# A change to a kernel

A Trainium2 kernel in Tile. Each change is traced through the code before it is run; then its result is given, and at the end why.

## The inputs

From the reference program:

~~~python
kernel_name = 'mk_sandwich_d1_jaxref_r4_4ece8e'
~~~

The reference program's inputs, by name, type and shape:

~~~text
L0_attn_x: float32 [16, 512, 256]
L0_attn_in_proj_w: float32 [1288, 256]
L0_attn_conv_w: float32 [768, 4]
L0_attn_conv_b: float32 [768]
L0_attn_dt_bias: float32 [8]
L0_attn_A_log: float32 [8]
L0_attn_D: float32 [8]
L0_attn_norm_w: float32 [512]
L0_attn_out_proj_w: float32 [256, 512]
L0_ffn_W1: float32 [1024, 256]
L0_ffn_b1: float32 [1024]
L0_ffn_W2: float32 [256, 1024]
L0_ffn_b2: float32 [256]
~~~

## The kernel

This version passes the check below.

~~~python
from contextlib import ExitStack
import concourse.bass as bass
import concourse.tile as tile
from concourse import mybir
from concourse.masks import make_identity
from concourse._compat import with_exitstack
F32 = mybir.dt.float32
BF16 = mybir.dt.bfloat16
AF = mybir.ActivationFunctionType
ALU = mybir.AluOpType
AX = mybir.AxisListType
PSUM = bass.MemoryType.PSUM
P = 128
L = 512
NC = L // P
DM = 256
DI = 512
NST = 128
NH = 8
HD = 64
CONV = DI + 2 * NST
NCV = CONV // P
DPROJ = 2 * DI + 2 * NST + NH
ZD = DI + NH
ZH = ZD // 2
FF = 1024
NF = FF // P
EPS = 1e-5
ATANH = [1.0 / k for k in (17, 15, 13, 11, 9, 7, 5, 3)]
@with_exitstack
def mamba_ffn_kernel(
    ctx: ExitStack,
    tc: tile.TileContext,
    x: bass.AP,
    w_in: bass.AP,
    conv_w: bass.AP,
    conv_b: bass.AP,
    dt_bias: bass.AP,
    a_log: bass.AP,
    d_skip: bass.AP,
    norm_w: bass.AP,
    w_out: bass.AP,
    w1: bass.AP,
    b1: bass.AP,
    w2: bass.AP,
    b2: bass.AP,
    out: bass.AP,
):
    nc = tc.nc
    NB = x.shape[0]
    const = ctx.enter_context(tc.tile_pool(name="const", bufs=1))
    io = ctx.enter_context(tc.tile_pool(name="io", bufs=3))
    sa = ctx.enter_context(tc.tile_pool(name="sa", bufs=2))
    three = ctx.enter_context(tc.tile_pool(name="three", bufs=3))
    one = ctx.enter_context(tc.tile_pool(name="one", bufs=1))
    big = ctx.enter_context(tc.tile_pool(name="big", bufs=4))
    sb = ctx.enter_context(tc.tile_pool(name="sb", bufs=2))
    small = ctx.enter_context(tc.tile_pool(name="small", bufs=3))
    dram = ctx.enter_context(tc.tile_pool(name="dram", bufs=2, space=bass.MemoryType.DRAM))
    ps_a = ctx.enter_context(tc.tile_pool(name="ps_a", bufs=4, space=PSUM))
    ps_tr = ctx.enter_context(tc.tile_pool(name="ps_tr", bufs=2, space=PSUM))
    ps_c = ctx.enter_context(tc.tile_pool(name="ps_c", bufs=2, space=PSUM))
    xin = {}
    def load_x(b):
        xt = io.tile([P, NC, DM], F32, tag="xin", name=f"xin_{b}")
        nc.sync.dma_start(xt, x[b].rearrange("(c p) d -> p c d", p=P))
        xin[b] = xt
    load_x(0)
    ident = const.tile([P, P], F32)
    make_identity(nc, ident)
    ones = const.tile([P, P], F32)
    nc.gpsimd.memset(ones, 1.0)
    incl = const.tile([P, P], F32)
    nc.gpsimd.affine_select(
        out=incl, in_=ones, compare_op=ALU.is_ge, fill=0.0, base=0,
        pattern=[[1, P]], channel_multiplier=-1,
    )
    after = const.tile([P, P], F32)
    nc.gpsimd.affine_select(
        out=after, in_=ones, compare_op=ALU.is_gt, fill=0.0, base=0,
        pattern=[[-1, P]], channel_multiplier=1,
    )
    rhs_e = const.tile([P, NC, NH, P], BF16)
    lhs_e = const.tile([P, NC, P], BF16)
    def exponent_constants():
        nc.gpsimd.affine_select(
            out=rhs_e[:, 0], in_=rhs_e[:, 0], compare_op=ALU.is_ge, fill=-1e30, base=126,
            pattern=[[0, NH], [1, P]], channel_multiplier=-2,
        )
        yield 1.0
        for j in range(3):
            nc.gpsimd.affine_select(
                out=rhs_e[:, 0], in_=rhs_e[:, 0], compare_op=ALU.not_equal, fill=-1.0, base=-j,
                pattern=[[-3, NH], [0, P]], channel_multiplier=1,
            )
            yield 1.0
        for j in range(2):
            nc.gpsimd.affine_select(
                out=lhs_e, in_=lhs_e, compare_op=ALU.not_equal, fill=1.0, base=126 - j,
                pattern=[[0, NC], [1, P]], channel_multiplier=-2,
            )
            yield 1.0
        nc.gpsimd.memset(lhs_e[0:27], 1.0)
        for c in range(1, NC):
            nc.gpsimd.tensor_copy(rhs_e[:, c], rhs_e[:, 0])
            yield 1.0
    mhalf = const.tile([P, NC], F32)
    nc.gpsimd.memset(mhalf, -0.5)
    win_sb = const.tile([P, 2, DPROJ], F32)
    win_v = w_in.rearrange("(k p) n -> p k n", p=P)
    nc.sync.dma_start(win_sb[:, :, ZD:], win_v[:, :, DI : DI + CONV])
    cw_sb = const.tile([P, NCV, 4], F32)
    nc.scalar.dma_start(cw_sb, conv_w)
    cb_sb = const.tile([P, NCV], F32)
    nc.scalar.dma_start(cb_sb, conv_b)
    nc.sync.dma_start(win_sb[:, :, 0 : ZH - NH], win_v[:, :, 0 : ZH - NH])
    nc.sync.dma_start(win_sb[:, :, ZH - NH : ZH], win_v[:, :, DI + CONV :])
    nc.sync.dma_start(win_sb[:, :, ZH:ZD], win_v[:, :, ZH - NH : DI])
    for b in range(1, min(3, NB)):
        load_x(b)
    dtb = const.tile([P, NH], F32)
    nc.scalar.dma_start(dtb, dt_bias.partition_broadcast(P))
    alog = const.tile([P, NH], F32)
    nc.scalar.dma_start(alog, a_log.partition_broadcast(P))
    dsk = const.tile([P, NH], F32)
    nc.scalar.dma_start(dsk, d_skip.partition_broadcast(P))
    nw_sb = const.tile([P, DI // P], F32)
    nc.scalar.dma_start(nw_sb, norm_w)
    b1_sb = const.tile([P, NF], F32)
    nc.scalar.dma_start(b1_sb, b1)
    b2_sb = const.tile([P, DM], F32)
    nc.scalar.dma_start(b2_sb, b2.partition_broadcast(P))
    wo_sb = const.tile([P, DI // P, DM], F32)
    nc.sync.dma_start(wo_sb, w_out.rearrange("(k p) n -> p k n", p=P))
    w1_in = one.tile([P, NF, L], F32, tag="hT", name="w1_in")
    w1_sb = w1_in[:, 0 : 2 * FF // L, :].rearrange("p f t -> p (f t)").rearrange(
        "p (k n) -> p k n", k=2
    )
    nc.sync.dma_start(w1_sb, w1.rearrange("(k p) n -> p k n", p=P))
    w1_bf = const.tile([P, 2, FF], BF16)
    w2_sb = const.tile([P, NF, DM], F32)
    nc.sync.dma_start(w2_sb, w2.rearrange("(k p) n -> p k n", p=P))
    negA = const.tile([P, NH], F32)
    nc.scalar.activation(negA, alog, AF.Exp)
    nc.vector.tensor_scalar_mul(negA, negA, -1.0)
    def fold_norm():
        for k in range(DI // P):
            nc.vector.tensor_scalar_mul(wo_sb[:, k, :], wo_sb[:, k, :], nw_sb[:, k : k + 1])
    def ternary(w, low, dst, n):
        part = small.tile([P, 1], F32, tag="tpart", name=f"tpart_{n}")
        nc.vector.tensor_reduce(part, w, AX.XY, ALU.add, apply_absolute_value=True)
        yield 1.0
        tot = ps_tr.tile([P, 512], F32, tag="tr", name=f"ttot_{n}")
        nc.tensor.matmul(tot[:, 0:1], ones, part, start=True, stop=True)
        half = small.tile([P, 1], F32, tag="thalf", name=f"thalf_{n}")
        nc.vector.tensor_scalar(half, tot[:, 0:1], 1.0 / (DM * FF), 1e-8, ALU.mult, ALU.max)
        nc.vector.tensor_scalar_mul(half, half, 0.5)
        nhalf = small.tile([P, 1], F32, tag="tnhalf", name=f"tnhalf_{n}")
        nc.vector.tensor_scalar_mul(nhalf, half, -1.0)
        yield 1.0
        flat, to = w.rearrange("p k n -> p (k n)"), dst.rearrange("p k n -> p (k n)")
        for j in range(4):
            at = slice(j * 512, (j + 1) * 512)
            nc.vector.tensor_scalar(low[:, j, :], flat[:, at], nhalf, None, ALU.is_lt)
            nc.vector.scalar_tensor_tensor(
                to[:, at], flat[:, at], half, low[:, j, :], ALU.is_gt, ALU.subtract
            )
            yield 1.0
    def weights():
        fold_norm()
        yield 1.0
        yield from ternary(w1_sb, w1_in[:, 4:8, :], w1_bf, 1)
        yield from ternary(w2_sb, w1_in[:, 0:4, :], w2_sb, 2)
    class Norm:
        def __init__(self, src, name):
            self.src = src
            self.st = small.tile([P, NC, 6], F32, tag="st", name=f"st_{name}")
            self.mv = small.tile([P, NC, 2], F32, tag="mv", name=f"mv_{name}")
            self.rs = small.tile([P, NC], F32, tag="rs", name=f"rs_{name}")
        def stats(self, *chunks):
            for c in chunks:
                nc.vector.bn_stats(self.st[:, c, :], self.src[:, c, :])
                nc.vector.bn_aggr(self.mv[:, c, :], self.st[:, c, :])
        def scale(self, lo, hi):
            nc.vector.tensor_scalar_add(self.rs[:, lo:hi], self.mv[:, lo:hi, 1], EPS)
            nc.gpsimd.tensor_tensor(
                self.rs[:, lo:hi], self.rs[:, lo:hi], mhalf[:, lo:hi], ALU.pow
            )
        def apply(self, dst, *chunks):
            for c in chunks:
                nc.vector.tensor_scalar(
                    dst[:, c, :], self.src[:, c, :], self.mv[:, c, 0:1], self.rs[:, c : c + 1],
                    ALU.subtract, ALU.mult,
                )
    def transposed(dst, src, name):
        for k in range(2):
            pt = ps_tr.tile([P, 512], F32, tag="tr", name=f"pt_{name}_{k}")
            for c in range(NC):
                nc.tensor.transpose(
                    pt[:, c * P : (c + 1) * P], src[:, c, k * P : (k + 1) * P], ident
                )
            nc.scalar.copy(dst[:, k, :], pt)
    def heads(t):
        return t.rearrange("p (h d) -> p h d", h=NH)
    def stage_a(b):
        x1, x1T = normed.pop(b)
        xbc = sa.tile([P, NCV, L], F32, tag="xbc", name=f"xbc_{b}")
        zs = three.tile([P, NC, DI], F32, tag="zs", name=f"zs_{b}")
        dt = sa.tile([P, NC, NH], F32, tag="dt", name=f"dt_{b}")
        seqs[b] = dict(x1=x1, dt=dt, xbc=xbc, zs=zs)
        late = []
        halves = [(m, q) for m in range(NC) for q in range(2)]
        for m in range(NCV):
            pm = ps_a.tile([P, L], F32, tag="a", name=f"pm_{b}_{m}")
            for k in range(2):
                nc.tensor.matmul(
                    pm, win_sb[:, k, ZD + m * P : ZD + (m + 1) * P], x1T[:, k, :],
                    start=(k == 0), stop=(k == 1),
                )
            cv = sb.tile([P, L], F32, tag="cv", name=f"cv_{b}_{m}", bufs=3)
            nc.scalar.activation(cv, pm, AF.Copy, scale=cw_sb[:, m, 3:4])
            for j in range(1, 4):
                nc.vector.scalar_tensor_tensor(
                    cv[:, j:], pm[:, 0 : L - j], cw_sb[:, m, 3 - j : 4 - j], cv[:, j:],
                    ALU.mult, ALU.add,
                )
            while late:
                late.pop()()
            yield 1.7
            for zm, q in [halves.pop(0) for _ in range(1 + (m % 3 == 0))]:
                pz = ps_a.tile([P, L], F32, tag="a", name=f"pz_{b}_{zm}_{q}")
                for k in range(2):
                    nc.tensor.matmul(
                        pz[:, 0:ZH], x1T[:, k, zm * P : (zm + 1) * P],
                        win_sb[:, k, q * ZH : (q + 1) * ZH],
                        start=(k == 0), stop=(k == 1),
                    )
                if q == 0:
                    nc.scalar.activation(zs[:, zm, 0 : ZH - NH], pz[:, 0 : ZH - NH], AF.Silu)
                    nc.scalar.copy(dt[:, zm, :], pz[:, ZH - NH : ZH])
                else:
                    nc.scalar.activation(zs[:, zm, ZH - NH :], pz[:, 0:ZH], AF.Silu)
                yield 0.87
            if m == NCV - 1:
                neg = small.tile([P, NC * NH], F32, tag="sp_n", name=f"sp_n_{b}")
                df = dt.rearrange("p c h -> p (c h)")
                nc.vector.tensor_tensor(
                    dt, dt, dtb.unsqueeze(1).to_broadcast([P, NC, NH]), ALU.add
                )
                nc.vector.scalar_tensor_tensor(neg, df, -1.0, df, ALU.mult, ALU.min)
                nc.vector.tensor_scalar_min(neg, neg, -1e-7)
                sil = small.tile([P, NC * NH], F32, tag="sp_s", name=f"sp_s_{b}")
                seqs[b].update(neg=neg, sil=sil)
                late.append(lambda: nc.scalar.activation(sil, neg, AF.Silu))
            late.append(
                lambda m=m, cv=cv: nc.scalar.activation(
                    xbc[:, m, :], cv, AF.Silu, bias=cb_sb[:, m : m + 1]
                )
            )
        while late:
            late.pop(0)()
    def stage_a0(b):
        norm = Norm(xin[b], f"a{b}")
        norm.stats(0, 1)
        yield 0.2
        norm.stats(2, 3)
        norm.scale(0, NC)
        yield 0.2
        rs = norm.rs
        off = small.tile([P, NC], F32, tag="off", name=f"off_{b}")
        nc.vector.scalar_tensor_tensor(off, norm.mv[:, :, 0], -1.0, rs, ALU.mult, ALU.mult)
        yield 0.2
        x1 = three.tile([P, NC, DM], F32, tag="x1", name=f"x1_{b}")
        for c in range(NC):
            nc.scalar.activation(
                x1[:, c, :], xin[b][:, c, :], AF.Identity,
                bias=off[:, c : c + 1], scale=rs[:, c : c + 1],
            )
        yield 0.4
        x1T = one.tile([P, 2, L], F32, tag="x1T", name=f"x1T_{b}")
        transposed(x1T, x1, f"a{b}")
        normed[b] = x1, x1T
        yield 0.9
    def stage_a2(b):
        W = NC * NH
        dt, neg, sil = seqs[b]["dt"], seqs[b].pop("neg"), seqs[b].pop("sil")
        df = dt.rearrange("p c h -> p (c h)")
        z = small.tile([P, W], F32, tag="sp_z", name=f"sp_z_{b}")
        nc.vector.scalar_tensor_tensor(z, neg, 2.0, sil, ALU.mult, ALU.subtract)
        nc.vector.reciprocal(z, z)
        nc.vector.tensor_mul(z, z, sil)
        e = small.tile([P, W], F32, tag="sp_e", name=f"sp_e_{b}")
        nc.vector.tensor_mul(e, z, z)
        acc = small.tile([P, W], F32, tag="sp_a", name=f"sp_a_{b}")
        nc.vector.tensor_scalar_mul(acc, e, ATANH[0])
        for k in ATANH[1:]:
            nc.vector.scalar_tensor_tensor(acc, acc, k, e, ALU.add, ALU.mult)
        nc.vector.scalar_tensor_tensor(acc, acc, 1.0, z, ALU.add, ALU.mult)
        nc.vector.tensor_scalar_max(df, df, 0.0)
        nc.vector.scalar_tensor_tensor(df, acc, 2.0, df, ALU.mult, ALU.add)
        a = small.tile([P, NC, NH], F32, tag="a", name=f"a_{b}")
        nc.vector.tensor_tensor(a, dt, negA.unsqueeze(1).to_broadcast([P, NC, NH]), ALU.mult)
        yield 0.5
        sums_of(b, a)
        yield 0.5
    def stage_b0(b):
        s = seqs[b]
        s["dec"] = small.tile([P, 3, NC, NH], F32, tag="dec", name=f"dec_{b}")
        nc.scalar.activation(
            s["dec"].rearrange("p i c h -> p (i c h)"), s["sums"].rearrange("p i w -> p (i w)"),
            AF.Exp,
        )
        yield 0.1
    def sums_of(b, a):
        W = NC * NH
        af = a.rearrange("p c h -> p (c h)")
        pd = ps_tr.tile([P, 512], F32, tag="tr", name=f"pd_{b}")
        for i, tri in enumerate((incl, after, ones)):
            nc.tensor.matmul(pd[:, i * W : (i + 1) * W], tri, af, start=True, stop=True)
        nc.tensor.matmul(pd[0:W, 3 * W : 3 * W + P], af, incl, start=True, stop=True)
        sums = small.tile([P, 3, W], F32, tag="sums", name=f"sums_{b}")
        nc.vector.tensor_copy(sums.rearrange("p i w -> p (i w)"), pd[:, 0 : 3 * W])
        cum = pd[0:W, 3 * W : 3 * W + P]
        cp = small.tile([W, 3, P], BF16, tag="cp", name=f"cp_{b}", bufs=1)
        rest = small.tile([W, P], F32, tag="cr", name=f"cr_{b}", bufs=1)
        nc.vector.tensor_copy(cp[:, 0, :], cum)
        nc.vector.tensor_sub(rest, cum, cp[:, 0, :])
        nc.vector.tensor_copy(cp[:, 1, :], rest)
        nc.vector.tensor_sub(cp[:, 2, :], rest, cp[:, 1, :])
        away = dram.tile([NC, NH, 3, P], BF16, tag="away", name=f"away_{b}")
        nc.sync.dma_start(away.rearrange("c h j t -> (c h) j t"), cp)
        nc.sync.dma_start(
            lhs_e[0:24], away.rearrange("c h j t -> (h j) c t")
        )
        nc.sync.dma_start(
            rhs_e[24:27].rearrange("j c h t -> j (c h) t"),
            away.rearrange("c h j t -> j (c h) t"),
        )
        seqs[b]["sums"] = sums
    def stage_b1(b, lo, hi):
        mts = seqs[b].setdefault("mts", [])
        for c in range(lo, hi):
            n = f"{b}_{c}"
            mt = big.tile([P, NH, P], F32, tag="mt", name=f"mt_{n}")
            for q in range(2):
                hs = slice(4 * q, 4 * q + 4)
                pe = ps_a.tile([P, 512], F32, tag="a", name=f"pe_{n}_{q}")
                nc.tensor.matmul(
                    pe, lhs_e[:, c, :], rhs_e[:, c, hs, :].rearrange("p h t -> p (h t)"),
                    start=True, stop=True,
                )
                nc.scalar.activation(mt[:, hs, :].rearrange("p h t -> p (h t)"), pe, AF.Exp)
                yield 0.25
            mts.append(mt)
    def stage_b2(b):
        s = seqs[b]
        dt, xbc, zs, dec, mts = s["dt"], s["xbc"], s["zs"], s["dec"], s["mts"]
        def over_d(t):
            return t.unsqueeze(2).to_broadcast([P, NH, HD])
        ss = small.tile([P, NC], F32, tag="ss", name=f"ss_{b}")
        def prepare(c):
            n = f"{b}_{c}"
            tok = slice(c * P, (c + 1) * P)
            px = ps_a.tile([P, 512], F32, tag="a", name=f"px_{n}")
            for m in range(4):
                nc.tensor.transpose(px[:, m * P : (m + 1) * P], xbc[:, m, tok], ident)
            xdt = sb.tile([P, DI], F32, tag="xdt", name=f"xdt_{n}")
            nc.vector.tensor_tensor(heads(xdt), heads(px), over_d(dt[:, c, :]), ALU.mult)
            xd = sb.tile([P, DI], F32, tag="xd", name=f"xd_{n}")
            nc.vector.tensor_tensor(heads(xd), heads(px), over_d(dsk), ALU.mult)
            pg = ps_tr.tile([P, 512], F32, tag="tr", name=f"pg_{n}")
            nc.tensor.matmul(pg[:, 0:P], xbc[:, 4, tok], xbc[:, 5, tok], start=True, stop=True)
            nc.tensor.transpose(pg[:, P : 2 * P], xbc[:, 4, tok], ident)
            cbt = sb.tile([P, P], F32, tag="cbt", name=f"cbt_{n}")
            nc.vector.tensor_tensor(cbt, pg[:, 0:P], incl, ALU.mult)
            bT = xend = None
            if c < NC - 1:
                bT = sb.tile([P, P], F32, tag="bT", name=f"bT_{n}")
                nc.vector.tensor_copy(bT, pg[:, P : 2 * P])
                xend = sb.tile([P, DI], F32, tag="xend", name=f"xend_{n}")
                nc.gpsimd.tensor_tensor(
                    heads(xend), heads(xdt), over_d(dec[:, 1, c, :]), ALU.mult
                )
            nc.vector.scalar_tensor_tensor(
                mts[c], mts[c], 1.0, cbt.unsqueeze(1).to_broadcast([P, NH, P]), ALU.min, ALU.mult
            )
            return xdt, xd, bT, xend
        state = None
        ready = prepare(0)
        yield 0.8
        ready_1 = prepare(1)
        yield 0.8
        for c in range(NC):
            n = f"{b}_{c}"
            tok = slice(c * P, (c + 1) * P)
            xdt, xd, bT, xend = ready
            if c < NC - 1:
                pst = ps_a.tile([P, DI], F32, tag="a", name=f"pst_{n}")
                nc.tensor.matmul(pst, bT, xend, start=True, stop=True)
                nstate = sb.tile([P, DI], F32, tag="state", name=f"state_{n}")
                if c == 0:
                    nc.vector.tensor_copy(nstate, pst)
                else:
                    nc.gpsimd.tensor_tensor(
                        heads(nstate), heads(state), over_d(dec[:, 2, c, :]), ALU.mult
                    )
                    nc.vector.tensor_tensor(nstate, pst, nstate, ALU.add)
                yield 0.9
            py = ps_a.tile([P, DI], F32, tag="a", name=f"py_{n}")
            for h in range(NH):
                nc.tensor.matmul(
                    py[:, h * HD : (h + 1) * HD], mts[c][:, h, :], xdt[:, h * HD : (h + 1) * HD],
                    start=True, stop=True,
                )
            y = sb.tile([P, DI], F32, tag="yt", name=f"y_{n}")
            nc.vector.tensor_tensor(y, py, xd, ALU.add)
            yield 1.7
            ready = ready_1
            if c + 2 < NC:
                ready_1 = prepare(c + 2)
                yield 0.8
            if c > 0:
                pi = ps_a.tile([P, DI], F32, tag="a", name=f"pi_{n}")
                nc.tensor.matmul(pi, xbc[:, 5, tok], state, start=True, stop=True)
                yi = one.tile([P, DI], F32, tag="yi", name=f"yi_{n}")
                nc.vector.tensor_tensor(heads(yi), heads(pi), over_d(dec[:, 0, c, :]), ALU.mult)
                nc.vector.tensor_tensor(y, y, yi, ALU.add)
            nc.gpsimd.tensor_tensor(zs[:, c, :], y, zs[:, c, :], ALU.mult)
            if c < NC - 1:
                nc.scalar.activation(y, zs[:, c, :], AF.Square, accum_out=ss[:, c : c + 1])
                state = nstate
            if c > 0:
                yield 0.9
        def close(y=y):
            nc.scalar.activation(y, zs[:, NC - 1, :], AF.Square, accum_out=ss[:, NC - 1 :])
            s["rms"] = small.tile([P, NC], F32, tag="rms", name=f"rms_{b}")
            nc.vector.tensor_scalar(s["rms"], ss, 1.0 / DI, EPS, ALU.mult, ALU.add)
            nc.gpsimd.tensor_tensor(s["rms"], s["rms"], mhalf, ALU.pow)
        s["close"] = close
    def stage_c1(b):
        s = seqs[b]
        g, x1 = s["zs"], s["x1"]
        att = one.tile([P, NC, DM], F32, tag="att", name=f"att_{b}")
        gTs = {}
        def turned(c):
            pt = ps_tr.tile([P, 512], F32, tag="tr", name=f"pgt_{b}_{c}")
            for k in range(4):
                nc.tensor.transpose(
                    pt[:, k * P : (k + 1) * P], g[:, c, k * P : (k + 1) * P], ident
                )
            gTs[c] = sb.tile([P, 4, P], F32, tag="gT", name=f"gT_{b}_{c}")
            nc.scalar.copy(gTs[c].rearrange("p k t -> p (k t)"), pt)
        turned(0)
        yield 0.45
        turned(1)
        yield 0.45
        s.pop("close")()
        rms = s["rms"]
        x2 = one.tile([P, NC, DM], F32, tag="x2", name=f"x2_{b}")
        x3 = one.tile([P, NC, DM], F32, tag="att", name=f"x3_{b}")
        norm_c, norm_f = Norm(att, f"c{b}"), Norm(x2, f"f{b}")
        def second_stream(lo, hi):
            norm_c.apply(x2, *range(lo, hi))
            nc.gpsimd.tensor_tensor(x2[:, lo:hi], x2[:, lo:hi], xin[b][:, lo:hi], ALU.add)
        def third_stream(lo, hi):
            norm_f.stats(*range(lo, hi))
            norm_f.scale(lo, hi)
        for c in range(NC):
            gT = gTs.pop(c)
            po = ps_c.tile([P, L], F32, tag="c", name=f"po_{b}_{c}")
            for k in range(4):
                nc.tensor.matmul(
                    po[:, 0:DM], gT[:, k, :], wo_sb[:, k, :], start=(k == 0), stop=(k == 3)
                )
            nc.vector.scalar_tensor_tensor(
                att[:, c, :], po[:, 0:DM], rms[:, c : c + 1], x1[:, c, :], ALU.mult, ALU.add
            )
            norm_c.stats(c)
            if c % 2 == 1:
                norm_c.scale(c - 1, c + 1)
            if c == 2:
                second_stream(0, 2)
            if c == 3:
                third_stream(0, 2)
            yield 1.7
            if c + 2 < NC:
                turned(c + 2)
                yield 0.45
        second_stream(2, 4)
        if b + 3 < NB:
            load_x(b + 3)
        norm_f.apply(x3, 0, 1)
        yield 2.0
        third_stream(2, 4)
        yield 2.0
        norm_f.apply(x3, 2, 3)
        yield 1.6
        rests = one.tile([P, 2, L], F32, tag="o", name=f"rests_{b}")
        x3p = one.tile([P, 3, 2, L], BF16, tag="x3p", name=f"x3p_{b}")
        for k in range(2):
            pt = ps_tr.tile([P, 512], F32, tag="tr", name=f"pt_f{b}_{k}")
            for c in range(NC):
                nc.tensor.transpose(
                    pt[:, c * P : (c + 1) * P], x3[:, c, k * P : (k + 1) * P], ident
                )
            nc.scalar.copy(x3p[:, 0, k, :], pt)
            nc.vector.tensor_sub(rests[:, k, :], pt, x3p[:, 0, k, :])
            yield 0.45
        for k in range(2):
            nc.scalar.copy(x3p[:, 1, k, :], rests[:, k, :])
            nc.gpsimd.tensor_sub(x3p[:, 2, k, :], rests[:, k, :], x3p[:, 1, k, :])
        s.update(x2=x2, x3p=x3p)
    def stage_c2(b):
        s = seqs.pop(b)
        x2, x3p = s["x2"], s["x3p"]
        hT = one.tile([P, NF, L], F32, tag="hT", name=f"hT_{b}")
        def passes(ph, f, lo, hi):
            for j in range(lo, hi):
                for k in range(2):
                    nc.tensor.matmul(
                        ph, w1_bf[:, k, f * P : (f + 1) * P], x3p[:, j, k, :],
                        start=(j == 0 and k == 0), stop=(j == 2 and k == 1),
                    )
        def bent(ph, f):
            nc.scalar.activation(hT[:, f, :], ph, AF.Gelu, bias=b1_sb[:, f : f + 1])
        phs = [ps_c.tile([P, L], F32, tag="c", name=f"ph_{b}_{f}") for f in range(2)]
        for f in range(2):
            passes(phs[f], f, 0, 2)
            yield 0.86
        for f in range(2):
            passes(phs[f], f, 2, 3)
            bent(phs[f], f)
            yield 0.44
        for f in range(2, NF):
            ph = ps_c.tile([P, L], F32, tag="c", name=f"ph_{b}_{f}")
            passes(ph, f, 0, 3)
            bent(ph, f)
            yield 1.3
        o = one.tile([P, NC, DM], F32, tag="o", name=f"o_{b}")
        norm_o = Norm(o, f"o{b}")
        def finish(lo, hi):
            norm_o.apply(o, *range(lo, hi))
            nc.gpsimd.tensor_tensor(o[:, lo:hi], o[:, lo:hi], x2[:, lo:hi], ALU.add)
            nc.sync.dma_start(
                out[b].rearrange("(c p) d -> p c d", p=P)[:, lo:hi], o[:, lo:hi]
            )
        for c in range(NC):
            pf = ps_c.tile([P, L], F32, tag="c", name=f"pf_{b}_{c}")
            for f in range(NF):
                nc.tensor.matmul(
                    pf[:, 0:DM], hT[:, f, c * P : (c + 1) * P], w2_sb[:, f, :],
                    start=(f == 0), stop=(f == NF - 1),
                )
                if f % 2 == 1 and f < NF - 1:
                    yield 0.86
            nc.vector.tensor_tensor(o[:, c, :], pf[:, 0:DM], b2_sb, ALU.add)
            norm_o.stats(c)
            if c % 2 == 1:
                norm_o.scale(c - 1, c + 1)
            if c == 2:
                finish(0, 2)
            yield 0.86
        endings.append(lambda: finish(2, 4))
    def chain(*stages):
        for st in stages:
            yield from st
    def interleave(*streams):
        live = [[g, w, lo, hi, 0.0] for g, w, lo, hi in streams]
        while live:
            at = [lo + (hi - lo) * done / w for _, w, lo, hi, done in live]
            i = at.index(min(at))
            step = next(live[i][0], None)
            if step is None:
                live.pop(i)
            else:
                live[i][4] += step
    def ending():
        while endings:
            endings.pop()()
        yield 0.1
    seqs = {}
    normed = {}
    endings = []
    A0_WORK, A_WORK, A2_WORK, B1_WORK, B2_WORK = 1.9, 17.2, 1.0, 1.0, 15.5
    C1_WORK, C2_WORK = 15.8, 24.2
    ordered = {
        mybir.EngineType.PE, mybir.EngineType.Activation, mybir.EngineType.Pool,
        mybir.EngineType.DVE,
    }
    with tc.manual_schedule(engines=ordered):
        nc.vector.memset(rhs_e[:, 0], 0.0)
        nc.vector.memset(lhs_e, 0.0)
        interleave(
            (chain(stage_a0(0), stage_a(0)), A0_WORK + A_WORK, 0.0, 1.0),
            (exponent_constants(), 9.0, 0.15, 0.9),
            *([(stage_a0(1), A0_WORK, 0.6, 1.0)] if NB > 1 else []),
        )
        interleave(
            (chain(stage_a2(0), stage_b0(0)), A2_WORK + 0.1, 0.0, 0.3),
            *([(stage_a(1), A_WORK, 0.0, 1.0)] if NB > 1 else []),
            (stage_b1(0, 0, 2), B1_WORK, 0.6, 0.95),
        )
        for i in range(NB + 1):
            first, second = [(ending(), 0.1, 0.08, 0.1)], []
            if i < NB:
                first.append((stage_b1(i, 2, NC), B1_WORK, 0.0, 0.2))
            if 0 < i < NB - 1:
                first.append((stage_a(i + 1), A_WORK, 0.0, 1.0))
            if i > 0:
                first.append((stage_c1(i - 1), C1_WORK, 0.0, 0.95))
                second.append((stage_c2(i - 1), C2_WORK, 0.04, 1.0))
            else:
                second.append((weights(), 13.0, 0.0, 0.9))
            if i < NB:
                second.append((stage_b2(i), B2_WORK, 0.0, 0.9))
            if i + 1 < NB:
                second.append((stage_a2(i + 1), A2_WORK, 0.15, 0.5))
                second.append((stage_b0(i + 1), 0.1, 0.6, 0.61))
                second.append((stage_b1(i + 1, 0, 2), B1_WORK, 0.75, 0.95))
            if i + 2 < NB:
                second.append((stage_a0(i + 2), A0_WORK, 0.5, 0.95))
            interleave(*first)
            interleave(*second)
        for _ in ending():
            pass
def kernel(
    L0_attn_x, L0_attn_in_proj_w, L0_attn_conv_w, L0_attn_conv_b, L0_attn_dt_bias, L0_attn_A_log,
    L0_attn_D, L0_attn_norm_w, L0_attn_out_proj_w, L0_ffn_W1, L0_ffn_b1, L0_ffn_W2, L0_ffn_b2,
):
    import numpy as np
    import concourse.bacc as bacc
    from concourse.bass_utils import run_bass_kernel_spmd
    def columns(v):
        return np.asarray(v).reshape(-1, P).T
    laid_out = {
        "x": L0_attn_x,
        "w_in": np.asarray(L0_attn_in_proj_w).T,
        "conv_w": np.asarray(L0_attn_conv_w).reshape(NCV, P, 4).transpose(1, 0, 2),
        "conv_b": columns(L0_attn_conv_b),
        "dt_bias": L0_attn_dt_bias,
        "a_log": L0_attn_A_log,
        "d_skip": L0_attn_D,
        "norm_w": columns(L0_attn_norm_w),
        "w_out": np.asarray(L0_attn_out_proj_w).T,
        "w1": np.asarray(L0_ffn_W1).T,
        "b1": columns(L0_ffn_b1),
        "w2": np.asarray(L0_ffn_W2).T,
        "b2": L0_ffn_b2,
    }
    nc = bacc.Bacc("TRN2", target_bir_lowering=False, num_devices=1)
    arrays, args = {}, []
    for name, v in laid_out.items():
        v = np.ascontiguousarray(v)
        arrays[f"in_{name}"] = v
        args.append(
            nc.dram_tensor(f"in_{name}", v.shape, mybir.dt.from_np(v.dtype), kind="ExternalInput").ap()
        )
    shape = arrays["in_x"].shape
    args.append(nc.dram_tensor("out_0", shape, F32, kind="ExternalOutput").ap())
    with tile.TileContext(nc) as tc:
        mamba_ffn_kernel(tc, *args)
    r = run_bass_kernel_spmd(nc, [arrays], core_ids=[0])
    return r.results[0]["out_0"]
~~~

## The check

Each version is built for the chip and then run in the instruction-level simulator with its race detector on. The run must end, and the outputs must be finite and agree with the reference within bounds. A version can fail by a data race, a semaphore race, a deadlock, NaN or inf, wrong values, a read of memory that it has not written, or a refusal by the build. The simulator fills memory that was never written with NaN and refuses most reads of bytes that still belong to an earlier tile. Tile gives a tile its slot at its first write; tiles of one tag take their slots in the order in which the code first writes them, while other ready work may be reordered; a deadlock over slots is found when the kernel is built.

## Change 1, to the kernel above

~~~diff
--- before.py
+++ after.py
@@ -143,34 +143,43 @@
     negA = const.tile([P, NH], F32)
     nc.scalar.activation(negA, alog, AF.Exp)
     nc.vector.tensor_scalar_mul(negA, negA, -1.0)
-    def fold_norm():
+    x3p_0 = one.tile([P, 3, 2, L], BF16, tag="x3p", name="low_2")
+    ternaries = {
+        1: (w1_sb, w1_in[:, 4:8, :].rearrange("p f t -> p (f t)"), w1_bf),
+        2: (w2_sb, x3p_0.rearrange("p j k t -> p (j k t)")[:, 0 : 4 * L], w2_sb),
+    }
+    halves = {}
+    def scales():
         for k in range(DI // P):
-            nc.vector.tensor_scalar_mul(wo_sb[:, k, :], wo_sb[:, k, :], nw_sb[:, k : k + 1])
-    def ternary(w, low, dst, n):
-        part = small.tile([P, 1], F32, tag="tpart", name=f"tpart_{n}")
-        nc.vector.tensor_reduce(part, w, AX.XY, ALU.add, apply_absolute_value=True)
-        yield 1.0
-        tot = ps_tr.tile([P, 512], F32, tag="tr", name=f"ttot_{n}")
-        nc.tensor.matmul(tot[:, 0:1], ones, part, start=True, stop=True)
-        half = small.tile([P, 1], F32, tag="thalf", name=f"thalf_{n}")
-        nc.vector.tensor_scalar(half, tot[:, 0:1], 1.0 / (DM * FF), 1e-8, ALU.mult, ALU.max)
-        nc.vector.tensor_scalar_mul(half, half, 0.5)
-        nhalf = small.tile([P, 1], F32, tag="tnhalf", name=f"tnhalf_{n}")
-        nc.vector.tensor_scalar_mul(nhalf, half, -1.0)
-        yield 1.0
+            nc.scalar.activation(
+                wo_sb[:, k, :], wo_sb[:, k, :], AF.Copy, scale=nw_sb[:, k : k + 1]
+            )
+        for n, (w, low, _) in ternaries.items():
+            part = small.tile([P, 1], F32, tag="tpart", name=f"tpart_{n}")
+            nc.vector.tensor_reduce(part, w, AX.XY, ALU.add, apply_absolute_value=True)
+            yield 1.0
+            tot = ps_tr.tile([P, 512], F32, tag="tr", name=f"ttot_{n}")
+            nc.tensor.matmul(tot[:, 0:1], ones, part, start=True, stop=True)
+            half = const.tile([P, 1], F32, name=f"thalf_{n}")
+            nc.vector.tensor_scalar(half, tot[:, 0:1], 1.0 / (DM * FF), 1e-8, ALU.mult, ALU.max)
+            nc.vector.tensor_scalar_mul(half, half, 0.5)
+            nhalf = const.tile([P, 1], F32, name=f"tnhalf_{n}")
+            nc.vector.tensor_scalar_mul(nhalf, half, -1.0)
+            flat = w.rearrange("p k n -> p (k n)")
+            for j in range(4):
+                at = slice(j * 512, (j + 1) * 512)
+                nc.gpsimd.tensor_scalar(low[:, at], flat[:, at], nhalf, None, ALU.is_lt)
+            halves[n] = half
+            yield 1.0
+    def ternary(n):
+        w, low, dst = ternaries[n]
         flat, to = w.rearrange("p k n -> p (k n)"), dst.rearrange("p k n -> p (k n)")
         for j in range(4):
             at = slice(j * 512, (j + 1) * 512)
-            nc.vector.tensor_scalar(low[:, j, :], flat[:, at], nhalf, None, ALU.is_lt)
             nc.vector.scalar_tensor_tensor(
-                to[:, at], flat[:, at], half, low[:, j, :], ALU.is_gt, ALU.subtract
+                to[:, at], flat[:, at], halves[n], low[:, at], ALU.is_gt, ALU.subtract
             )
             yield 1.0
-    def weights():
-        fold_norm()
-        yield 1.0
-        yield from ternary(w1_sb, w1_in[:, 4:8, :], w1_bf, 1)
-        yield from ternary(w2_sb, w1_in[:, 0:4, :], w2_sb, 2)
     class Norm:
         def __init__(self, src, name):
             self.src = src
@@ -276,7 +285,10 @@
                 x1[:, c, :], xin[b][:, c, :], AF.Identity,
                 bias=off[:, c : c + 1], scale=rs[:, c : c + 1],
             )
+        normed[b] = x1
         yield 0.4
+    def stage_t0(b):
+        x1 = normed[b]
         x1T = one.tile([P, 2, L], F32, tag="x1T", name=f"x1T_{b}")
         transposed(x1T, x1, f"a{b}")
         normed[b] = x1, x1T
@@ -456,7 +468,13 @@
         yield 0.45
         s.pop("close")()
         rms = s["rms"]
-        x2 = one.tile([P, NC, DM], F32, tag="x2", name=f"x2_{b}")
+        last = b == NB - 1
+        if last:
+            x2 = io.tile([P, NC, DM], F32, tag="xin", name=f"x2_{b}")
+            rests = io.tile([P, NC, DM], F32, tag="xin", name=f"rests_{b}")
+            rests = rests.rearrange("p c d -> p (c d)").rearrange("p (k t) -> p k t", k=2)
+        else:
+            x2 = one.tile([P, NC, DM], F32, tag="x2", name=f"x2_{b}")
         x3 = one.tile([P, NC, DM], F32, tag="att", name=f"x3_{b}")
         norm_c, norm_f = Norm(att, f"c{b}"), Norm(x2, f"f{b}")
         def second_stream(lo, hi):
@@ -467,7 +485,10 @@
             norm_f.scale(lo, hi)
         for c in range(NC):
             gT = gTs.pop(c)
-            po = ps_c.tile([P, L], F32, tag="c", name=f"po_{b}_{c}")
+            if last:
+                po = ps_a.tile([P, L], F32, tag="a", name=f"po_{b}_{c}")
+            else:
+                po = ps_c.tile([P, L], F32, tag="c", name=f"po_{b}_{c}")
             for k in range(4):
                 nc.tensor.matmul(
                     po[:, 0:DM], gT[:, k, :], wo_sb[:, k, :], start=(k == 0), stop=(k == 3)
@@ -482,7 +503,7 @@
                 second_stream(0, 2)
             if c == 3:
                 third_stream(0, 2)
-            yield 1.7
+            yield 1.3
             if c + 2 < NC:
                 turned(c + 2)
                 yield 0.45
@@ -490,12 +511,13 @@
         if b + 3 < NB:
             load_x(b + 3)
         norm_f.apply(x3, 0, 1)
-        yield 2.0
+        yield 3.0
         third_stream(2, 4)
-        yield 2.0
+        yield 2.6
         norm_f.apply(x3, 2, 3)
-        yield 1.6
-        rests = one.tile([P, 2, L], F32, tag="o", name=f"rests_{b}")
+        yield 2.6
+        if not last:
+            rests = one.tile([P, 2, L], F32, tag="o", name=f"rests_{b}")
         x3p = one.tile([P, 3, 2, L], BF16, tag="x3p", name=f"x3p_{b}")
         for k in range(2):
             pt = ps_tr.tile([P, 512], F32, tag="tr", name=f"pt_f{b}_{k}")
@@ -555,12 +577,18 @@
                     yield 0.86
             nc.vector.tensor_tensor(o[:, c, :], pf[:, 0:DM], b2_sb, ALU.add)
             norm_o.stats(c)
+            if b == NB - 1:
+                norm_o.scale(c, c + 1)
+                finish(c, c + 1)
+                yield 0.86
+                continue
             if c % 2 == 1:
                 norm_o.scale(c - 1, c + 1)
             if c == 2:
                 finish(0, 2)
             yield 0.86
-        endings.append(lambda: finish(2, 4))
+        if b < NB - 1:
+            endings.append(lambda: finish(2, 4))
     def chain(*stages):
         for st in stages:
             yield from st
@@ -581,8 +609,8 @@
     seqs = {}
     normed = {}
     endings = []
-    A0_WORK, A_WORK, A2_WORK, B1_WORK, B2_WORK = 1.9, 17.2, 1.0, 1.0, 15.5
-    C1_WORK, C2_WORK = 15.8, 24.2
+    A0_WORK, T0_WORK, A_WORK, A2_WORK, B1_WORK, B2_WORK = 1.0, 0.9, 17.2, 1.0, 0.5, 15.5
+    C1_WORK, C2_WORK = 16.1, 24.2
     ordered = {
         mybir.EngineType.PE, mybir.EngineType.Activation, mybir.EngineType.Pool,
         mybir.EngineType.DVE,
@@ -591,38 +619,51 @@
         nc.vector.memset(rhs_e[:, 0], 0.0)
         nc.vector.memset(lhs_e, 0.0)
         interleave(
-            (chain(stage_a0(0), stage_a(0)), A0_WORK + A_WORK, 0.0, 1.0),
+            (chain(stage_a0(0), stage_t0(0), stage_a(0)), A0_WORK + T0_WORK + A_WORK, 0.0, 1.0),
             (exponent_constants(), 9.0, 0.15, 0.9),
-            *([(stage_a0(1), A0_WORK, 0.6, 1.0)] if NB > 1 else []),
+            (stage_a0(1), A0_WORK, 0.4, 0.9),
         )
         interleave(
-            (chain(stage_a2(0), stage_b0(0)), A2_WORK + 0.1, 0.0, 0.3),
-            *([(stage_a(1), A_WORK, 0.0, 1.0)] if NB > 1 else []),
-            (stage_b1(0, 0, 2), B1_WORK, 0.6, 0.95),
+            (stage_a2(0), A2_WORK, 0.0, 0.6),
+            (scales(), 4.0, 0.35, 0.9),
+            (
+                chain(stage_t0(1), stage_a(1), stage_b0(0), stage_b1(0, 0, NC)),
+                T0_WORK + A_WORK + 2.1, 0.0, 1.0,
+            ),
         )
-        for i in range(NB + 1):
-            first, second = [(ending(), 0.1, 0.08, 0.1)], []
-            if i < NB:
-                first.append((stage_b1(i, 2, NC), B1_WORK, 0.0, 0.2))
-            if 0 < i < NB - 1:
-                first.append((stage_a(i + 1), A_WORK, 0.0, 1.0))
+        for i in range(NB - 1):
             if i > 0:
-                first.append((stage_c1(i - 1), C1_WORK, 0.0, 0.95))
+                interleave(
+                    (ending(), 0.1, 0.08, 0.1),
+                    *([(ternary(2), 4.0, 0.1, 0.7)] if i == 1 else []),
+                    (stage_a(i + 1), A_WORK, 0.0, 1.0),
+                    (stage_c1(i - 1), C1_WORK, 0.0, 0.97),
+                )
+            second = [
+                (stage_b2(i), B2_WORK, 0.0, 0.9),
+                (stage_a2(i + 1), A2_WORK, 0.15, 0.5),
+                (stage_b0(i + 1), 0.1, 0.5, 0.51),
+                (stage_b1(i + 1, 0, 2), 2 * B1_WORK, 0.68, 0.8),
+                (stage_b1(i + 1, 2, 3), B1_WORK, 0.86, 0.9),
+                (stage_b1(i + 1, 3, 4), B1_WORK, 0.95, 0.99),
+            ]
+            if i > 0:
                 second.append((stage_c2(i - 1), C2_WORK, 0.04, 1.0))
             else:
-                second.append((weights(), 13.0, 0.0, 0.9))
-            if i < NB:
-                second.append((stage_b2(i), B2_WORK, 0.0, 0.9))
-            if i + 1 < NB:
-                second.append((stage_a2(i + 1), A2_WORK, 0.15, 0.5))
-                second.append((stage_b0(i + 1), 0.1, 0.6, 0.61))
-                second.append((stage_b1(i + 1, 0, 2), B1_WORK, 0.75, 0.95))
+                second.append((ternary(1), 4.0, 0.1, 0.5))
             if i + 2 < NB:
-                second.append((stage_a0(i + 2), A0_WORK, 0.5, 0.95))
-            interleave(*first)
+                second.append(
+                    (chain(stage_a0(i + 2), stage_t0(i + 2)), A0_WORK + T0_WORK, 0.5, 0.95)
+                )
             interleave(*second)
-        for _ in ending():
-            pass
+        interleave(
+            (ending(), 0.1, 0.05, 0.06),
+            (stage_c1(NB - 2), C1_WORK, 0.0, 0.33),
+            (stage_b2(NB - 1), B2_WORK, 0.0, 0.62),
+            (stage_c2(NB - 2), C2_WORK, 0.34, 0.97),
+            (stage_c1(NB - 1), C1_WORK, 0.63, 1.0),
+        )
+        interleave((ending(), 0.1, 0.05, 0.06), (stage_c2(NB - 1), C2_WORK, 0.0, 1.0))
 def kernel(
     L0_attn_x, L0_attn_in_proj_w, L0_attn_conv_w, L0_attn_conv_b, L0_attn_dt_bias, L0_attn_A_log,
     L0_attn_D, L0_attn_norm_w, L0_attn_out_proj_w, L0_ffn_W1, L0_ffn_b1, L0_ffn_W2, L0_ffn_b2,
~~~

### Trace

1. The diff, hunk by hunk.
 - `fold_norm`, `ternary` and `weights` become `scales()` and `ternary(n)`. The low mask of w2 moves to `x3p_0` (pool `one`, tag `x3p`, BF16). Masks move to GpSimd, the `wo_sb` fold to ScalarE, `half` and `nhalf` to `const`.
 - `stage_a0` loses its transpose, which becomes `stage_t0` (tag `x1T`).
 - `stage_c1`, last batch: `x2` and `rests` go to `io` tag `xin` (3 slots), `po` to `ps_a` tag `a` (4 banks). Some yields change.
 - `stage_c2`, last batch: each chunk is finished at once and no ending is queued.
 - The driver gets new weights and orders, and all `stage_b1` work for a batch comes before its `stage_b2`.

2. Low masks. For n=1, `low` is `w1_in[:, 4:8, :]` flattened, 2048 fp32; `w1_sb` is `w1_in[:, 0:4]`, so the halves are disjoint. For n=2, `x3p_0` holds 3·2·512 = 3072 BF16 and the slice takes 2048. Four slices of 512 cover each mask, all written in `scales()` before `ternary(n)` reads them. 0 and 1 are exact in BF16. No mask byte is read unwritten.

3. Does `x3p_0` outlive the first write of batch 0's real `x3p`? `ternary(2)` runs at i=1 at positions 0.1, 0.25, 0.4, 0.55 and ends at 0.7. `stage_c1(0)` reaches its x3p write after 0.9 + 5.2 + 0.9 + 3.0 + 2.6 + 2.6 = 15.2 of 16.1, position 0.97·15.2/16.1 = 0.916. The last read of the mask precedes the next first write.

4. Operand legality. `nc.gpsimd.tensor_scalar` has an SBUF input, SBUF output and SBUF pointer scalar `nhalf`. The Trainium skill's PSUM page bars GpSimd only from PSUM, and `tot` is read by VectorE. `nc.scalar.activation(..., AF.Copy, scale=nw_sb[...])` has the form of the `cv` line.

5. `half = const.tile([P, 1], F32, name=f"thalf_{n}")` has no tag. Would `thalf_1` and `thalf_2` share one slot of `const` (bufs=1)? `halves[1]` is read in `ternary(1)`, after `thalf_2` is written, so sharing would block VectorE on its own later read. A default tag comes from the variable name when nothing else names the tile; here explicit distinct names are given. With the tile's own name as the tag the two are separate. The printed lines do not decide this entirely, so it stays as a residual risk. `nhalf` is last read by GpSimd inside its own trip and is harmless either way.

6. x1T, one slot. `stage_t0(1)` now follows all of `stage_a(0)`, so x1T_0 has been read. `stage_t0(i + 2)` is in the second interleave of i and `stage_a(i + 1)` in the earlier one. `normed[b] = x1` is set in `stage_a0` before `stage_t0` reads it. Closed by order.

7. mt, four slots. At trip i, `stage_b2(i)` scales by 0.9/15.5. The py matmuls come at work 2.5, 5.9, 10.2 and 12.8, positions 0.145, 0.343, 0.592 and 0.743. The next batch's mt 0 and 1 start at 0.68, mt 2 at 0.86, mt 3 at 0.95. Each successor is first written after its predecessor's last read. Batch 0 writes all four into fresh slots.

8. `lhs_e`, `rhs_e` and `dec`. `sums_of(i + 1)` at 0.15 to 0.5 overwrites the exponents; all `stage_b1(i)` work was issued in an earlier interleave, and `stage_b1(i + 1)` starts at 0.68. In the opening, `stage_b0(0)` comes at (0.9 + 17.2)/20.2 = 0.90, while `stage_a2(0)` ends at 0.6, so `sums` exists.

9. io slots for the last batch. After xin_{NB-1}, `x2` takes the slot of xin_{NB-3}, whose last reader is `second_stream` of `stage_c1(NB - 3)`, and `rests` takes that of xin_{NB-2}, last read in `stage_c1(NB - 2)`, over by 0.33. xin_{NB-1} keeps its own slot for the addition into `x2`. Shapes: 4·256 = 1024 regrouped as 2·512. No cycle.

10. Final interleave, dictionary keys. `stage_c1(NB - 2)` sums to 7.0 + 8.2 + 0.9 = 16.1, so its tail with `s.update` runs at 0.33, before `stage_c2(NB - 2)` pops the entry at 0.34. `stage_b2(NB - 1)` sums to 15.4, so `s["close"]` is set at 0.616, before `stage_c1(NB - 1)` starts at 0.63.

11. Final interleave, single slots. x3p_{NB-2} is last read at work below 10.4 of 24.2, position 0.61; x3p_{NB-1} is written near 0.98. `att` of the last batch starts after 0.63, `x3` of the earlier one ended by 0.33. `rests_{NB-2}` (tag `o`) comes at 0.31, after the ending at 0.05. `o_{NB-2}` is finished at 0.05 of the closing interleave, before the first `pf` add. `x2_{NB-2}` is not displaced, since the last x2 is elsewhere.

12. Statistics tiles (`st`, `mv`, `rs`, 3 slots). First writes of `mv`: c(NB-1) at 0.651, o(NB-2) at about 0.678, f(NB-1) at about 0.761. Three are live, with c(NB-2) and f(NB-2) gone by 0.33. o(NB-1) comes after c(NB-1) is released. The count is exactly met and not exceeded.

13. PSUM. In the last batch `po` uses `ps_a`, by then left by `stage_b2`; `stage_c2(NB - 2)` keeps both `ps_c` slots for `phs` across yields without a competitor. Every `ps_tr` user writes and reads within one step. The bank total is unchanged at 8.

14. Batch count. The new code assumes batch 1 and the i == 1 trip, so NB ≥ 3; `xin` prefetching by three points to a larger NB. `ternary(2)` then precedes `stage_c2(0)`, and `finish(c, c + 1)` covers chunks 0 to 3 once each.

15. Forecast. Every reused slot examined has its next first write after the last read, and no key is read early. The riskiest new access is the mask in the `x3p` slot, closed by 0.7 against 0.916 in step 3. What remains is the tag of `thalf_1` and `thalf_2` in step 5, which would be a build-time deadlock, with the explicit names speaking for separate slots. A pass is expected.

Verdict before the run: it passes the check (chance of passing: 82 in 100).

### Result

The version passed the check. It also gave the right result on a Trainium2 chip.

## Why change 1 passed

A near version deadlocked:

~~~text
DeadlockException: Deadlock detected!
Tile xin_3_922 (needed by I-923, InstDMACopy from kernel.py::66) is waiting for a slot of tag 'xin' of pool 'io' (bufs=3); all of that tag's slots are held by xin_0_90, xin_1_116, xin_2_118.
Tile x1T_1_274 (needed by I-280, InstTensorCopy from kernel.py::211) is waiting for a slot of tag 'x1T' of pool 'one' (bufs=1); all of that tag's slots are held by x1T_0_167.
Tile pm_0_5_314 (needed by I-315, InstMatmult from kernel.py::225) is waiting for a slot of tag 'a' of pool 'ps_a' (bufs=4); all of that tag's slots are held by pm_0_4_298, pz_0_2_0_287, pz_0_2_1_294, pz_0_3_0_309.
[cut]
~~~

From that version to this one:

~~~diff
--- before.py
+++ after.py
@@ -286,5 +286,8 @@
                 bias=off[:, c : c + 1], scale=rs[:, c : c + 1],
             )
+        normed[b] = x1
         yield 0.4
+    def stage_t0(b):
+        x1 = normed[b]
         x1T = one.tile([P, 2, L], F32, tag="x1T", name=f"x1T_{b}")
         transposed(x1T, x1, f"a{b}")
@@ -607,5 +610,5 @@
     normed = {}
     endings = []
-    A0_WORK, A_WORK, A2_WORK, B1_WORK, B2_WORK = 1.9, 17.2, 1.0, 0.5, 15.5
+    A0_WORK, T0_WORK, A_WORK, A2_WORK, B1_WORK, B2_WORK = 1.0, 0.9, 17.2, 1.0, 0.5, 15.5
     C1_WORK, C2_WORK = 16.1, 24.2
     ordered = {
@@ -617,12 +620,15 @@
         nc.vector.memset(lhs_e, 0.0)
         interleave(
-            (chain(stage_a0(0), stage_a(0)), A0_WORK + A_WORK, 0.0, 1.0),
+            (chain(stage_a0(0), stage_t0(0), stage_a(0)), A0_WORK + T0_WORK + A_WORK, 0.0, 1.0),
             (exponent_constants(), 9.0, 0.15, 0.9),
-            (stage_a0(1), A0_WORK, 0.4, 0.85),
+            (stage_a0(1), A0_WORK, 0.4, 0.9),
         )
         interleave(
             (stage_a2(0), A2_WORK, 0.0, 0.6),
             (scales(), 4.0, 0.35, 0.9),
-            (chain(stage_a(1), stage_b0(0), stage_b1(0, 0, NC)), A_WORK + 2.1, 0.0, 1.0),
+            (
+                chain(stage_t0(1), stage_a(1), stage_b0(0), stage_b1(0, 0, NC)),
+                T0_WORK + A_WORK + 2.1, 0.0, 1.0,
+            ),
         )
         for i in range(NB - 1):
@@ -647,5 +653,7 @@
                 second.append((ternary(1), 4.0, 0.1, 0.5))
             if i + 2 < NB:
-                second.append((stage_a0(i + 2), A0_WORK, 0.5, 0.95))
+                second.append(
+                    (chain(stage_a0(i + 2), stage_t0(i + 2)), A0_WORK + T0_WORK, 0.5, 0.95)
+                )
             interleave(*second)
         interleave(
~~~

The change could most easily have broken at the single `x1T` slot. In the near version, `stage_a0(1)` still ended with the transpose, reached at 0.4 + 0.45·1.0/1.9 = 0.637. The main stream reaches `pz_0_2_0` at 12.18/19.1 = 0.638, so the `x1T_1` copy is queued before it on in-order ScalarE.

The copy waits for `x1T_0`, which PE still needs through `pm_0_5` and `pz_0_3_1`. Behind the copy stand the ScalarE reads of `pz_0_2_0`, `pz_0_2_1`, `pm_0_4` and `pz_0_3_0`. These are exactly the four holders of tag `a` that the message names, so `pm_0_5` finds no bank. The line about `xin_3` is likely a further wait behind the cycle.

In this version `stage_t0` holds the transpose, and `chain(stage_t0(1), stage_a(1), ...)` starts only after the interleave with all of `stage_a(0)`. Later, `stage_t0(i + 2)` follows `stage_a(i + 1)` by a whole interleave.

The kernel before the change had the same order and survived on spacing. Its copy came at 0.6 + 0.4/1.9 = 0.811, after the `pm_0_4` reads, leaving three tiles (`pz_0_3_0`, `pm_0_5`, `pz_0_3_1`) for four banks. The rule comes from the message and code: a first write waits for its slot, and an in-order engine holds everything behind it.

The trace in hindsight. The forecast was right. Step 6 decided it: "`stage_t0(1)` now follows all of `stage_a(0)`". It closes the `x1T` slot, though it does not spell out the ring through ScalarE and the four `ps_a` banks.

Step 8 is off in one number: "(0.9 + 17.2)/20.2 = 0.90". The yields of `stage_a` sum to 6·1.7 + 8·0.87 = 17.16, so the point is 18.06/20.2 = 0.894. The order it supports stands.

Step 5 left the tag of `thalf_1` and `thalf_2` open, on unprinted builder behaviour; the pass shows that no deadlock arises there. Step 14's floor of three batches is settled too: `xin_3` in the message means at least four.

To carry over. When a stage that first writes a bufs=1 tile is moved within hand-ordered engine queues, check whether the old tile's remaining readers need PSUM slots that only instructions queued behind that write can free, and count those slots against bufs.
